# A change to a kernel

A Trainium2 kernel in raw Bass. Each change is traced through the code before it is run; then its result is given, and at the end why.

## The inputs

From the reference program:

~~~python
kernel_name = 'mk_early_fusion_d1_tok_img1024_r4_8daf4b'
~~~

The reference program's inputs, by name, type and shape:

~~~text
x: float32 [32, 3, 96, 96]
txt: float32 [32, 32, 256]
L0_tok_ln1_g: float32 [768]
L0_tok_ln1_b: float32 [768]
L0_tok_W_proj: float32 [768, 256]
L0_tok_b_proj: float32 [256]
L0_tok_ln2_g: float32 [256]
L0_tok_ln2_b: float32 [256]
L0_tok_cls_token: float32 [1, 1, 256]
L0_tok_pos_emb: float32 [1, 37, 256]
L0_attn_q_w: float32 [16, 64, 256]
L0_attn_q_b: float32 [16, 1, 64]
L0_attn_k_w: float32 [16, 64, 256]
L0_attn_k_b: float32 [16, 1, 64]
L0_attn_v_w: float32 [16, 64, 256]
L0_attn_v_b: float32 [16, 1, 64]
L0_attn_l_w: float32 [256, 1024]
L0_attn_l_b: float32 [1, 256]
L0_ffn_w_g: float32 [256, 8]
L0_ffn_c_fc: float32 [8, 256, 1024]
L0_ffn_c_proj: float32 [8, 1024, 256]
~~~

## The kernel

This version passes the check below. Parts that the changes do not touch are left out, as marked.

~~~python
from contextlib import ExitStack
import concourse.bass as bass
from concourse import mybir
F32 = mybir.dt.float32
F32R = mybir.dt.float32r
BF16 = mybir.dt.bfloat16
I32 = mybir.dt.int32
U32 = mybir.dt.uint32
ALU = mybir.AluOpType
ACT = mybir.ActivationFunctionType
AX = mybir.AxisListType.X
BATCH, SEQ, D = 32, 69, 256
NPATCH, NTXT, PD = 36, 32, 768
HEADS, HD = 16, 64
NEXP, FF, TOPK = 8, 1024, 2
TOKENS = BATCH * SEQ
CAP = TOPK * 5 * TOKENS // (4 * NEXP)
CAP += CAP % 2
EPS = 1e-5
SCALE = HD ** -0.5
KD = D // 128
KP = PD // 128
KF = FF // 128
PAIRS = HEADS // 2
PT = BATCH * NPATCH // 128
PIECE = 3 * HEADS * HD // 6
A_LN = 3
PBUF = 5
WARM = 8
BPG = 4
GROUPS = BATCH // BPG
GT = BPG * SEQ
TPG = 3
TR = GT // TPG
TILES = GROUPS * TPG
NQKV = 3 * PAIRS
UNITS = 2 * BPG
BANKS = 4
LEAD = 2
RING = 4
EACH = 2 * BPG
ALL = UNITS * GROUPS
ROW = D + 1 + NEXP
XT = 6
XR = -(-CAP // (2 * XT)) * 2
SIZES = [min(XR, CAP - t * XR) for t in range(XT)]
HALVES = ((0, XT // 2 * XR), (XT // 2 * XR, CAP))
CHOICES = TOPK * NEXP
PARTS = 2
SPOTS = NEXP * PARTS * XT
PICKS = 11
PLACED = 4
SPREAD = 4
FOUND = 4
FAR = 1 << 15
# ... lines 56 to 75 left out
POS_RUNS = runs(0, 1 + NPATCH)
PATCH_RUNS = [patch_runs(p) for p in range(PT)]
def moved(p, last):
    return 16 * sum(len(PATCH_RUNS[i]) for i in range(p, last + 1, 4))
TEXT_RUNS = runs(1 + NPATCH, NTXT)
class Step:
    def __init__(self, i, k=None, span=1):
        self.i, self.k, self.span = i, k, span
# ... lines 84 to 96 left out
def wait(eng, sem, step, f):
    assert step.k is None or f(step.i) >= 0
    if step.k is not None or f(step.i) > 0:
        eng.wait_ge(sem, step.of(f))
def wait_apart(eng, sem, step, f):
    wait(eng, sem, step, f)
    if step.k is not None:
        eng.nop(nofuse=True)
# ... lines 105 to 131 left out
def program(nc, patches, txt, ln1_g, ln1_b, w_proj, b_proj, ln2_g, ln2_b, cls, pos,
            w_qkv, b_qkv, w_l, b_l, w_g, c_fc, c_proj, ident_in, id_parts, out):
    USE = bank_uses()
    x2_dram = nc.dram_tensor("token_rows", (TOKENS, ROW), F32, kind="Internal").ap()
    ctx = ExitStack()
    with ctx:
        def sb(name, shape, dt=F32, stack=ctx):
            return stack.enter_context(nc.sbuf_tensor(name, shape, dt))
        def sem(name):
            return ctx.enter_context(nc.semaphore(name))
        pair = [ctx.enter_context(nc.psum_tensor(f"pair{i}", [128, 2, 512], F32)) for i in range(2)]
        shared = [ctx.enter_context(nc.psum_tensor(f"shared{i}", [128, 512], F32)) for i in range(2)] + [pair[1][:, i, :] for i in range(2)]
        vt_ps = ctx.enter_context(nc.psum_tensor("vt_ps", [128, 512], F32))
        ct_ps = ctx.enter_context(nc.psum_tensor("ct_ps", [128, 512], F32))
        ident = sb("ident", [128, 128])
# ... lines 147 to 192 left out
        wq_hi = sb("wq_hi", [128, KD, NQKV * 128], F32R, bmem)
        wq_lo = sb("wq_lo", [128, KD, NQKV * 128], F32R, bmem)
        wl_hi = sb("wl_hi", [128, PAIRS, D], F32R, bmem)
# ... lines 196 to 216 left out
        b2_sb = sb("b2_sb", [128, D], F32, bmem)
        bp_sb = sb("bp_sb", [2, D], F32, bmem)
        with ExitStack() as amem:
            pT_hi = [sb(f"pT_hi{i}", [128, KP, 128], F32R, amem) for i in range(2)]
            pT_lo = [sb(f"pT_lo{i}", [128, KP, 128], F32R, amem) for i in range(2)]
            a_stat = sb("a_stat", [128, 2, 6], F32, amem)
            a_mv = [sb(f"a_mv{i}", [128, 2], F32, amem) for i in range(4)]
            a_var = [sb(f"a_var{i}", [128, 1], F32, amem) for i in range(4)]
            stat_row = [sb(f"stat_row{i}", [2, 128], F32, amem) for i in range(2)]
            gain_bias = sb("gain_bias", [128, KP, 2], F32, amem)
            sums = sb("sums", [2, D], F32, amem)
            g1_sb = sb("g1_sb", [128, KP], F32, amem)
            b1_sb = sb("b1_sb", [128, KP], F32, amem)
        flat0 = raw0[:, :]
        wq_raw = raw1[:, :].rearrange("p (k n) -> p k n", k=KD)
        wl_raw = flat0[:, 0:PAIRS * D].rearrange("p (k n) -> p k n", k=PAIRS)
        at = PAIRS * D
        wp_raw = flat0[:, at:at + KP * D].rearrange("p (k n) -> p k n", k=KP)
# ... lines 235 to 237 left out
        wp_hi = ctx0[0][:, :, :].rearrange("p c n -> p (c n)")[:, 0:KP * D].rearrange("p (k n) -> p k n", k=KP)
        wp_lo = ctx0[1][:, :, :].rearrange("p c n -> p (c n)")[:, 0:KP * D].rearrange("p (k n) -> p k n", k=KP)
        with ExitStack() as smem:
            xT_hi = [sb(f"xT_hi{i}", [128, KD, GT], F32R, smem) for i in range(2)]
            xT_lo = [sb(f"xT_lo{i}", [128, KD, GT], F32R, smem) for i in range(2)]
            expo = [sb(f"expo{i}", [SEQ, EACH, SEQ], F32, smem) for i in range(2)]
            vals = [sb(f"vals{i}", [SEQ, EACH, HD], F32, smem) for i in range(2)]
            top = sb("top", [SEQ, EACH], F32, smem)
            zsum = sb("zsum", [SEQ, EACH], F32, smem)
            zinv = sb("zinv", [SEQ, EACH], F32, smem)
            x2T = raw1[:, KD * GT:2 * KD * GT].rearrange("p (k n) -> p k n", k=KD)
            xn = sb("xn", [TR, TPG, D], F32, smem)
            n_stat = sb("n_stat", [TR, TPG, 6], F32, smem)
            n_mv = sb("n_mv", [TR, TPG, 2], F32, smem)
            n_rs = sb("n_rs", [TR, TPG], F32, smem)
            m_stat = sb("m_stat", [TR, TPG, 6], F32, smem)
            m_mv = sb("m_mv", [TR, TPG, 2], F32, smem)
            m_rs = sb("m_rs", [TR, TPG], F32, smem)
        bmem.close()
        with ExitStack() as cmem:
            raw_fc = sb("raw_fc", [128, KD, FF], F32, cmem)
# ... lines 259 to 269 left out
        s_const, s_wp, s_gain, s_bp, s_small, s_wll, s_pos, s_ident, s_class, s_text = (
            sem(n) for n in ("s_const", "s_wp", "s_gain", "s_bp", "s_small", "s_wll", "s_pos", "s_ident", "s_class", "s_text"))
        s_wql = [sem(f"s_wql{i}") for i in range(6)]
        s_patch = [sem(f"s_patch{i}") for i in range(PBUF)]
        s_rows = [sem(f"s_rows{i}") for i in range(4)]
        s_zeros, s_half, s_masks, s_n_rs, s_m_rs = (
            sem(n) for n in ("s_zeros", "s_half", "s_masks", "s_n_rs", "s_m_rs"))
        s_a_ln, s_a_std, s_z_rs, s_turned, s_stat, s_pT, s_pT_hi, s_pT_lo, s_z, s_z1, s_z_ln, s_zmul, s_zrow = (
            sem(n) for n in ("s_a_ln", "s_a_std", "s_z_rs", "s_turned", "s_stat", "s_pT", "s_pT_hi", "s_pT_lo", "s_z", "s_z1", "s_z_ln",
                             "s_zmul", "s_zrow"))
        s_wp_hi, s_wp_lo, s_wq_hi, s_wq_lo, s_wq_lo2, s_wl_hi, s_wl_lo, s_gb, s_cs, s_sums = (
            sem(n) for n in ("s_wp_hi", "s_wp_lo", "s_wq_hi", "s_wq_lo", "s_wq_lo2", "s_wl_hi", "s_wl_lo", "s_gb", "s_cs", "s_sums"))
# ... lines 282 to 295 left out
        s_xg = [[sem(f"s_xg{i}_{h}") for h in range(2)] for i in range(2)]
        s_xe, s_xe_hi, s_xe_lo, s_mid, s_gelu, s_act_hi, s_act_lo, s_y, s_yrow, s_added = (
            sem(n) for n in ("s_xe", "s_xe_hi", "s_xe_lo", "s_mid", "s_gelu", "s_act_hi", "s_act_lo", "s_y", "s_yrow", "s_added"))
        y_banks = [shared[0], shared[1], pair[0][:, 0, :], pair[0][:, 1, :], shared[0], shared[1]]
        def use(kind, step, shift, c):
            bank = USE[(kind, step.i + shift, c)][0]
            return bank, lambda i: USE[(kind, i + shift, c)][1]
        def f32(ap):
            return ap.bitcast(F32)
# ... lines 305 to 392 left out
            sp.wait_ge(s_added, 16 * XT * NEXP)
        @block.gpsimd
        def _(pool):
            pool.memset(half[:, :], -0.5).then_inc(s_half, 1)
            pool.memset(plus_half[:, :], 0.5).then_inc(s_half, 1)
            pool.memset(bp_sb[:, :], 0.0).then_inc(s_bp, 1)
            pool.memset(part_of[:, :], 1.0 / D).then_inc(s_part_of, 1)
            pool.memset(pos_sb[:, :, :], 0.0).then_inc(s_zeros, 1)
            pool.memset(ones[:, :], 1.0).then_inc(s_masks, 1)
            pool.memset(tri[:, :], 1.0).then_inc(s_masks, 1)
            pool.memset(minus1[:, :], -1.0).then_inc(s_masks, 1)
            pool.wait_ge(s_masks, 3)
            pool.affine_select(out=tri[:, :], in_=tri[:, :], compare_op=ALU.is_gt, fill=0.0, base=0,
                               pattern=[[1, TR]], channel_multiplier=-1).then_inc(s_masks, 1)
# ... lines 407 to 426 left out
            def add_positions(st, shift):
                g = st.of(lambda i: i + shift)
                r = rows[:, g * TPG:(g + 1) * TPG, 0:D] if st.k is None else rows[:, bass.ds(g * TPG, TPG), 0:D]
                pool.tensor_tensor(r, r, pos_sb[:, :, :], ALU.add).then_inc(s_h, 1)
            def root_patches(i):
                pool.wait_ge(s_a_ln, A_LN * (i + 1))
                pool.tensor_tensor(a_mv[i % 4][:, 1:2], a_var[i % 4][:, :], plus_half[:, :], ALU.pow).then_inc(s_a_std, 1)
            def root_rows(i):
                pool.wait_ge(s_z_ln, 3 * (i + 1))
                pool.tensor_tensor(z_rs[i % 2][:, :], z_rs[i % 2][:, :], half[:, 0:1], ALU.pow).then_inc(s_z_rs, 1)
            def shift_rows(i):
                z = z_row[i % 4][:, :]
                pool.wait_ge(s_zmul, i + 1)
                pool.tensor_tensor(z, z, b2_sb[:, :], ALU.add).then_inc(s_zrow, 1)
            def low_wq(n):
                w = slice(n * PIECE, (n + 1) * PIECE)
                pool.wait_ge(s_wq_hi, n + 1)
                pool.tensor_tensor(wq_lo[:, 0, w], wq_raw[:, 0, w], f32(wq_hi[:, 0, w]), ALU.subtract).then_inc(s_wq_lo, 1)
            def rows_here(last):
                for p in range(4):
                    pool.wait_ge(s_rows[p], moved(p, last))
            def root_in(st, shift):
                root(n_rs[:, :], st, s_n_ln, lambda i: 3 * (i + shift + 1), s_n_rs)
# ... lines 450 to 456 left out
            for i in range(PT):
                if i + 2 < PT:
                    root_patches(i + 2)
                if i >= 1:
                    shift_rows(i - 1)
                if 1 <= i <= 6:
                    low_wq(i - 1)
                root_rows(i)
                if i == 5:
                    pool.wait_ge(s_pos, 16 * len(POS_RUNS))
                    pool.wait_ge(s_class, 16 * BPG)
                    pool.wait_ge(s_text, 16 * len(TEXT_RUNS))
                    rows_here(1)
                    add_positions(Step(0), 0)
                if i == 7:
                    root_in(Step(0), 0)
            shift_rows(PT - 1)
            def root_mid(st, shift):
                if st.i + shift >= 1:
                    wait_apart(pool, s_sent, st, lambda i: 16 * (i + shift))
                root(m_rs[:, :], st, s_m_ln, lambda i: 3 * (i + shift + 1), s_m_rs)
                g = st.of(lambda i: i + shift)
                t = slice(g * TPG, (g + 1) * TPG) if st.k is None else bass.ds(g * TPG, TPG)
                pool.tensor_copy(sent[:, :, D:D + 1].bitcast(I32), ids[:, t, :]).then_inc(s_ids, 1)
            def weigh(st, shift):
                def before(n):
                    wait(pool, s_prob, st, lambda i: 6 * (i + shift) + n)
                wait(pool, s_pick, st, lambda i: PICKS * (i + shift + 1))
                pool.tensor_tensor(gap[:, :], best[:, 1, :], best[:, 0, :], ALU.subtract).then_inc(s_gap, 1)
                wait(pool, s_egap, st, lambda i: i + shift + 1)
                pool.tensor_tensor(denom[:, :], e_gap[:, :], minus1[0:TR, :], ALU.subtract).then_inc(s_prob, 1)
                before(1)
                pool.tensor_tensor(prob[:, 0, :], denom[:, :], minus1[0:TR, :], ALU.pow).then_inc(s_prob, 1)
                before(2)
                pool.tensor_tensor(prob[:, 1, :], prob[:, 0, :], e_gap[:, :], ALU.mult).then_inc(s_prob, 1)
                before(3)
                for k in range(TOPK):
                    pool.tensor_tensor(part[:, k, :, :], chosen[:, :, k, :],
                                       prob[:, k, :].unsqueeze(2).broadcast_to([TR, TPG, NEXP]), ALU.mult).then_inc(s_prob, 1)
                before(5)
                pool.tensor_tensor(sent[:, :, D + 1:], part[:, 0, :, :], part[:, 1, :, :], ALU.add).then_inc(s_prob, 1)
            def store_x2(st, shift):
                wait(pool, s_prob, st, lambda i: 6 * (i + shift + 1))
                wait(pool, s_ids, st, lambda i: i + shift + 1)
                wait_apart(pool, s_x2, st, lambda i: i + shift + 1)
                g = st.of(lambda i: i + shift)
                pool.dma_start(x2_tile[:, bass.ds(g * TPG, TPG), :], sent[:, :, :]).then_inc(s_sent, 16)
# ... lines 504 to 526 left out
            def weigh_last():
# ... lines 528 to 538 left out
                for k in range(TOPK):
                    pool.tensor_tensor(part[:, k, :, :], chosen[:, :, k, :],
                                       prob[:, k, :].unsqueeze(2).broadcast_to([TR, TPG, NEXP]), ALU.mult).then_inc(s_prob, 1)
                before(2)
                pool.tensor_tensor(sent[:, :, D + 1:], part[:, 0, :, :], part[:, 1, :, :], ALU.add).then_inc(s_prob, 1)
            def stage_b(g):
                if g >= 2:
                    spread(Step(g), -2)
                if g + 1 < GROUPS:
                    root_in(Step(g), 1)
                if g + 2 < GROUPS:
                    add_positions(Step(g), 2)
                if g == 0:
                    pool.wait_ge(s_masks, 13)
                    pool.wait_ge(s_parts, 16)
                if g >= 1:
                    root_mid(Step(g), -1)
                    weigh(Step(g), -1)
                    store_x2(Step(g), -1)
            rows_here(2)
            add_positions(Step(0), 1)
            rows_here(PT - 1)
            for g in range(GROUPS):
                stage_b(g)
            pool.wait_ge(s_h2, GROUPS - 3)
            for i in range(2):
                pool.memset(xg[i][:, :, :], 0.0).then_inc(s_zeros, 1)
            pool.wait_ge(s_zeros, 3)
            pool.memset(xg[0][:, :, D:D + 1].bitcast(I32), FAR).then_inc(s_blank, 1)
            spread(Step(GROUPS), -2)
# ... lines 569 to 598 left out
        def _(act):
            def high_patches(i):
                act.wait_ge(s_pT, i + 1)
                if i >= 2:
                    act.wait_ge(s_z, i - 1)
                for h in range(2):
                    act.activation(pT_hi[i % 2][:, 3 * h:3 * h + 3, :],
                                   pair[i % 2][:, h, 0:384].rearrange("p (k n) -> p k n", k=3), ACT.Copy).then_inc(s_pT_hi, 1)
            def put_stats(i):
                act.wait_ge(s_turned, i + 1)
                if i >= 2:
                    act.wait_ge(s_z, i - 1)
                act.activation(stat_row[i % 2][:, :], vt_ps[0:2, 0:128], ACT.Copy).then_inc(s_stat, 1)
            def scale_rows(i):
                z = z_row[i % 4][:, :]
                act.wait_ge(s_z1, i + 1)
                act.wait_ge(s_z_rs, i + 1)
                act.activation(z, z, ACT.Copy, scale=z_rs[i % 2][:, 0:1]).then_inc(s_zmul, 1)
            def high_wq(n):
                w = slice(n * PIECE, (n + 1) * PIECE)
                act.wait_ge(s_wql[n], 16)
                act.activation(wq_hi[:, :, w], wq_raw[:, :, w], ACT.Copy).then_inc(s_wq_hi, 1)
            high_patches(0)
            act.wait_ge(s_gain, 32)
            act.wait_ge(s_wp, 16)
            for k in range(KP):
                act.activation(wp_hi[:, k, :], wp_raw[:, k, :], ACT.Copy, scale=g1_sb[:, k:k + 1]).then_inc(s_wp_hi, 1)
            for i in range(PT):
                if i + 1 < PT:
                    high_patches(i + 1)
                put_stats(i)
                if i >= 1:
                    scale_rows(i - 1)
                if i < 6:
                    high_wq(i)
                if i >= PT - 2:
                    act.wait_ge(s_wll, 16)
                    w = slice((i - PT + 2) * 4, (i - PT + 3) * 4)
                    act.activation(wl_hi[:, w, :], wl_raw[:, w, :], ACT.Copy).then_inc(s_wl_hi, 1)
            scale_rows(PT - 1)
            def put_qkv(m, j):
                bank, nth = USE[("qkv", m, j)]
                act.wait_ge(s_full[bank], nth)
                c = 3 * (m % UNITS) + j
                act.activation(qkv[m % RING][:, j, :], shared[bank][:, 0:GT], ACT.Identity,
                               bias=bq_sb[:, c:c + 1]).then_inc(s_free[bank], 1)
            def put_xT(st, shift, blocks=range(KD)):
                for c in blocks:
                    bank, nth = use("xt", st, shift, c)
                    wait(act, s_full[bank], st, nth)
                    act.activation(xT_hi[(st.i + shift) % 2][:, c, :], shared[bank][:, 0:GT], ACT.Copy).then_inc(s_xT_hi, 1)
            def put_exp(st, u):
                n = lambda i: UNITS * i + u + 1
                wait(act, s_sub, st, lambda i: n(i) + 1)
                e = expo[(u + 1) % 2][:, :, :]
                act.activation(e, e, ACT.Exp, scale=SCALE).then_inc(s_exp, 1)
# ... lines 655 to 666 left out
            def put_x2T(st, shift):
                for c in range(KD):
                    bank, nth = use("x2t", st, shift, c)
                    wait(act, s_full[bank], st, nth)
                    act.activation(x2T[:, c, :], shared[bank][:, 0:GT], ACT.Copy).then_inc(s_free[bank], 1)
            act.wait_ge(s_const, 48)
            put_xT(Step(0), 0)
            for m in range(LEAD):
                for j in range(3):
                    put_qkv(m, j)
            put_exp(Step(-1), UNITS - 1)
            def take_rows():
                act.wait_ge(s_m_ln, 3 * (GROUPS - 1) + 1)
                for n, (a, b) in enumerate(((0, 1), (1, TPG))):
                    bank, nth = USE[("ytr", GROUPS - 1, n)]
                    copied = act.activation(h2[:, a:b, :], shared[bank][0:TR, 0:(b - a) * D].rearrange("p (t d) -> p t d", d=D),
                                            ACT.Copy).then_inc(s_free[bank], 1)
                bank, nth = USE[("ytr", GROUPS - 1, 0)]
                act.wait_ge(s_free[bank], nth)
                bank, nth = USE[("ytr", GROUPS - 1, 1)]
                act.wait_ge(s_free[bank], nth)
                act.sem_inc(s_h2, 1)
            def unit(m):
                g, u = divmod(m, UNITS)
                if m >= 1:
                    put_ctx(Step((m - 1) // UNITS), (m - 1) % UNITS)
                if g >= 1 and u in (1, 3):
                    put_y(Step(g), -1, range(u // 2, u // 2 + 1))
                if g + 1 < GROUPS and u == 5:
                    put_xT(Step(g), 1)
                if g >= 1 and u == 5:
                    put_x2T(Step(g), -1)
                if m + LEAD < ALL:
                    put_qkv(m + LEAD, 0)
                    put_qkv(m + LEAD, 1)
                if m + 1 < ALL:
                    put_exp(Step(g), u)
                if m + LEAD < ALL:
                    put_qkv(m + LEAD, 2)
                if g >= 1 and u == 7:
                    put_gap(Step(g), -1)
# ... lines 708 to 748 left out
        def _(dve):
            def norm_patches(i):
                dve.wait_ge(s_patch[i % PBUF], 16 * (i // PBUF + 1))
                x = patch[i % PBUF]
                for h in range(2):
                    stats = dve.bn_stats(a_stat[:, h, :], x[:, h * 384:(h + 1) * 384])
                stats.then_inc(s_a_ln, 1)
                if i >= 4:
                    dve.wait_ge(s_turned, i - 3)
                dve.wait_ge(s_a_ln, A_LN * i + 1)
                dve.bn_aggr(a_mv[i % 4][:, :], a_stat[:, :, :].rearrange("p a b -> p (a b)")).then_inc(s_a_ln, 1)
                dve.wait_ge(s_a_ln, A_LN * i + 2)
                dve.tensor_scalar(a_var[i % 4][:, :], a_mv[i % 4][:, 1:2], EPS, None, ALU.add).then_inc(s_a_ln, 1)
            def low_patches(i):
                for h in range(2):
                    dve.wait_ge(s_pT_hi, 2 * i + h + 1)
                    dve.tensor_tensor(pT_lo[i % 2][:, 3 * h:3 * h + 3, :],
                                      pair[i % 2][:, h, 0:384].rearrange("p (k n) -> p k n", k=3),
                                      f32(pT_hi[i % 2][:, 3 * h:3 * h + 3, :]), ALU.subtract).then_inc(s_pT_lo, 1)
            def norm_z(i):
                p = i % 2
                z = z_row[i % 4][:, :]
                raw = shared[p][:, 0:D]
                dve.wait_ge(s_z, i + 1)
                dve.bn_stats(z_stat[:, :], raw).then_inc(s_z_ln, 1)
                dve.wait_ge(s_z_ln, 3 * i + 1)
                dve.bn_aggr(z_mv[p][:, :], z_stat[:, :]).then_inc(s_z_ln, 1)
                dve.wait_ge(s_z_ln, 3 * i + 2)
                if i >= 2:
                    dve.wait_ge(s_zmul, i - 1)
                dve.scalar_tensor_tensor(z_rs[p][:, :], a_var[i % 4][:, :], EPS, z_mv[p][:, 1:2], ALU.mult, ALU.add).then_inc(s_z_ln, 1)
                dve.wait_ge(s_small, 32)
                if i >= 4:
                    dve.wait_ge(s_rows[i % 4], moved(i % 4, i - 4))
                dve.scalar_tensor_tensor(z, raw, z_mv[p][:, 0:1], g2_sb[:, :], ALU.subtract, ALU.mult).then_inc(s_z1, 1)
# ... lines 784 to 788 left out
            def norm_in(st, shift):
                src = rows_of(st, shift)
                wait(dve, s_h, st, lambda i: i + shift + 1)
                for t in range(TPG):
                    stats = dve.bn_stats(n_stat[:, t, :], src[t])
                stats.then_inc(s_n_ln, 1)
                wait_apart(dve, s_n_ln, st, lambda i: 3 * (i + shift) + 1)
                for t in range(TPG):
                    stats = dve.bn_aggr(n_mv[:, t, :], n_stat[:, t, :])
                stats.then_inc(s_n_ln, 1)
                wait(dve, s_n_ln, st, lambda i: 3 * (i + shift) + 2)
                dve.tensor_scalar(n_rs[:, :], n_mv[:, :, 1], EPS, None, ALU.add).then_inc(s_n_ln, 1)
            def low_wl(h):
                dve.wait_ge(s_wl_hi, h + 1)
                w = slice(h * PAIRS // 2, (h + 1) * PAIRS // 2)
                dve.tensor_tensor(wl_lo[:, w, :], wl_raw[:, w, :], f32(wl_hi[:, w, :]), ALU.subtract).then_inc(s_wl_lo, 1)
            def norm_in_end(st, shift):
                src = rows_of(st, shift)
                wait(dve, s_n_rs, st, lambda i: i + shift + 1)
                for t in range(TPG):
                    done = dve.tensor_scalar(xn[:, t, :], src[t], n_mv[:, t, 0:1], n_rs[:, t:t + 1],
                                             ALU.subtract, ALU.mult)
                done.then_inc(s_xn, 1)
            norm_patches(0)
            low_patches(0)
            dve.wait_ge(s_gain, 32)
            dve.tensor_scalar(gain_bias[:, :, 0], g1_sb[:, :], -1.0, None, ALU.mult).then_inc(s_gb, 1)
            dve.tensor_copy(gain_bias[:, :, 1], b1_sb[:, :]).then_inc(s_gb, 1)
            for k in range(KP):
                dve.wait_ge(s_wp_hi, k + 1)
                dve.scalar_tensor_tensor(wp_lo[:, k, :], wp_raw[:, k, :], g1_sb[:, k:k + 1], f32(wp_hi[:, k, :]),
                                         ALU.mult, ALU.subtract).then_inc(s_wp_lo, 1)
            norm_patches(1)
            for i in range(PT):
                if i + 1 < PT:
                    low_patches(i + 1)
                if i == 0:
                    dve.wait_ge(s_cs, 1)
                    dve.wait_ge(s_bp, 17)
                    dve.tensor_tensor(sums[:, :], ct_ps[0:2, 0:D], bp_sb[:, :], ALU.add).then_inc(s_sums, 1)
                if i + 2 < PT:
                    norm_patches(i + 2)
                if 1 <= i <= 6:
                    w = slice((i - 1) * PIECE, i * PIECE)
                    dve.wait_ge(s_wq_hi, i)
                    dve.tensor_tensor(wq_lo[:, 1, w], wq_raw[:, 1, w], f32(wq_hi[:, 1, w]), ALU.subtract).then_inc(s_wq_lo2, 1)
                if i == 7:
                    norm_in(Step(0), 0)
                norm_z(i)
            norm_in_end(Step(0), 0)
            def low_xT(st, shift):
                for c in range(KD):
                    bank, nth = use("xt", st, shift, c)
                    wait(dve, s_xT_hi, st, lambda i: KD * (i + shift) + c + 1)
                    dve.tensor_tensor(xT_lo[(st.i + shift) % 2][:, c, :], shared[bank][:, 0:GT],
                                      f32(xT_hi[(st.i + shift) % 2][:, c, :]), ALU.subtract)\
                        .then_inc(s_xT_lo, 1)
                    dve.wait_ge(s_xT_lo, st.of(lambda i: KD * (i + shift) + c + 1))
                    dve.sem_inc(s_free[bank], 1)
            def take_max(st, u):
                sc = pair[0][0:SEQ, :, 0:GT].rearrange("s e (q k) -> s e q k", k=SEQ)
                tp = top[:, :].rearrange("s (e q) -> s e q", e=2)
                ex = expo[u % 2][:, :, :].rearrange("s (e q) k -> s e q k", e=2)
                wait(dve, s_score, st, lambda i: UNITS * i + u + 1)
                dve.tensor_reduce(tp, sc, AX, ALU.max).then_inc(s_top, 1)
                wait(dve, s_top, st, lambda i: UNITS * i + u + 1)
                wait(dve, s_ctx, st, lambda i: UNITS * i + u - 1)
                dve.tensor_tensor(ex, sc, tp.unsqueeze(3).broadcast_to([SEQ, 2, BPG, SEQ]), ALU.subtract)\
                    .then_inc(s_sub, 1)
# ... lines 858 to 897 left out
            def residual(st, shift):
                g = st.of(lambda i: i + shift)
                parts = ((0, 1), (1, TPG))
                for n, (a, b) in enumerate(parts):
                    bank, nth = use("ytr", st, shift, n)
                    wait(dve, s_full[bank], st, nth)
                    src = rows[:, g * TPG + a:g * TPG + b, 0:D] if st.k is None else rows[:, bass.ds(g * TPG + a, b - a), 0:D]
                    dve.tensor_tensor(h2[:, a:b, :], shared[bank][0:TR, 0:(b - a) * D].rearrange("p (t d) -> p t d", d=D),
                                      src, ALU.add).then_inc(s_free[bank], 1)
# ... lines 907 to 997 left out
            def add_table(st, shift):
                bank, nth = use("table", st, shift, 0)
                wait(dve, s_full[bank], st, nth)
                flat = table[:, :, :, :].rearrange("p c n s -> p (c n s)")
                dve.tensor_tensor(flat, flat, shared[bank][0:XR, 0:TOPK * SPOTS], ALU.add).then_inc(s_free[bank], 1)
            low_xT(Step(0), 0)
            take_max(Step(0), 0)
            def unit(m):
                g, u = divmod(m, UNITS)
                st = Step(g)
                more, before = g + 1 < GROUPS, g >= 1
                if m == 0:
                    dve.wait_ge(s_masks, 13)
                if u == 2 and g == 0:
                    middle_gates()
# ... lines 1013 to 1023 left out
                    norm_in(st, 1)
                if u == 1 and more:
                    norm_in_end(st, 1)
                if u in (2, 4) and g == 0:
                    low_wl(u // 2 - 1)
                if u == 3 and before:
                    residual(st, -1)
# ... lines 1031 to 1129 left out
        def _(pe):
            def three(dst, terms, first=True, last=True):
                for n, (l_hi, l_lo, r_hi, r_lo) in enumerate(terms):
                    pe.matmul(dst, l_hi, r_hi, start=(first and n == 0), stop=False)
                    pe.matmul(dst, l_hi, r_lo, start=False, stop=False)
                    done = pe.matmul(dst, l_lo, r_hi, start=False, stop=(last and n == len(terms) - 1))
                return done
            def turn_patches(i):
                pe.wait_ge(s_patch[i % PBUF], 16 * (i // PBUF + 1))
                if i >= 2:
                    pe.wait_ge(s_pT_lo, 2 * (i - 1))
                for k in range(KP):
                    done = pe.transpose(pair[i % 2][:, k // 3, k % 3 * 128:(k % 3 + 1) * 128],
                                        patch[i % PBUF][:, k * 128:(k + 1) * 128], ident[:, :])
                done.then_inc(s_pT, 1)
            def turn_stats(i):
                pe.wait_ge(s_a_std, i + 1)
                if i >= 1:
                    pe.wait_ge(s_stat, i)
                pe.transpose(vt_ps[0:2, 0:128], a_mv[i % 4][:, :], ident[:, :]).then_inc(s_turned, 1)
            def warm(n):
                for _ in range(n):
                    pe.matmul(ct_ps[:, 0:D], wp_hi[:, 0, 0:128], wp_hi[:, 0, :], start=True, stop=True)
            def project(i):
                p = i % 2
                if i == 0:
                    pe.wait_ge(s_wp, 16)
                    pe.wait_ge(s_wp_lo, KP)
                pe.wait_ge(s_pT_lo, 2 * (i + 1))
                if i >= 2:
                    pe.wait_ge(s_z1, i - 1)
                three(shared[p][:, 0:D], [(pT_hi[p][:, k, :], pT_lo[p][:, k, :], wp_hi[:, k, :], wp_lo[:, k, :])
                                          for k in range(KP)], last=False)
                if i == 0:
                    pe.wait_ge(s_gb, 2)
                    for k in range(KP):
                        done = pe.matmul(ct_ps[0:2, 0:D], gain_bias[:, k, :], wp_raw[:, k, :], start=(k == 0), stop=(k == KP - 1))
                    done.then_inc(s_cs, 1)
                    pe.wait_ge(s_sums, 1)
                pe.wait_ge(s_stat, i + 1)
                pe.matmul(shared[p][:, 0:D], stat_row[p][:, :], sums[:, :], start=False, stop=True).then_inc(s_z, 1)
            pe.wait_ge(s_ident, 16)
            turn_patches(0)
            turn_patches(1)
            turn_stats(0)
            for i in range(PT):
                if i >= 1:
                    if i + 1 < PT:
                        turn_patches(i + 1)
                    turn_stats(i)
                project(i)
                if 1 <= i < PT - 1:
                    warm(WARM)
            def free(st, kind, shift, c):
                bank, nth = use(kind, st, shift, c)
                wait(pe, s_free[bank], st, lambda i: nth(i) - 1)
                return bank
# ... lines 1187 to 1191 left out
            def turn_x(st, shift, blocks=range(KD)):
                wait(pe, s_xn, st, lambda i: i + shift + 1)
                for c in blocks:
                    bank = free(st, "xt", shift, c)
                    for t in range(TPG):
                        done = pe.transpose(shared[bank][:, t * TR:(t + 1) * TR], xn[:, t, c * 128:(c + 1) * 128],
                                            ident[0:TR, 0:TR])
                    done.then_inc(s_full[bank], 1)
            def project_qkv(m, j):
                g, u = divmod(m, UNITS)
                if u == 0 and j == 0:
                    pe.wait_ge(s_xT_lo, KD * (g + 1))
                bank, nth = USE[("qkv", m, j)]
                if nth > 1:
                    pe.wait_ge(s_free[bank], nth - 1)
                w = slice((3 * u + j) * 128, (3 * u + j + 1) * 128)
                x_hi, x_lo = xT_hi[g % 2], xT_lo[g % 2]
                three(shared[bank][:, 0:GT], [(wq_hi[:, k, w], wq_lo[:, k, w], x_hi[:, k, :], x_lo[:, k, :])
                                              for k in range(KD)]).then_inc(s_full[bank], 1)
# ... lines 1211 to 1319 left out
                        done = pe.matmul(shared[bank][0:XR, k * SPOTS:(k + 1) * SPOTS], in_row[:, c, :],
                                         in_spot[:, c, :, :].rearrange("p e s -> p (e s)"), start=(t == 0), stop=(t == TPG - 1))
                done.then_inc(s_full[bank], 1)
            pe.wait_ge(s_z1, PT)
            turn_x(Step(0), 0)
            pe.wait_ge(s_wq_lo, 6)
            pe.wait_ge(s_wq_lo2, 6)
            for m in range(LEAD):
                for j in range(3):
                    project_qkv(m, j)
                    if (m, j) == (1, 0):
                        score(0)
            pe.wait_ge(s_const, 48)
            pe.wait_ge(s_masks, 5)
            def unit(m):
                g, u = divmod(m, UNITS)
                st = Step(g)
                more, before, blocks = g + 1 < GROUPS, g >= 1, m + LEAD < ALL
                if m >= 1:
                    context(Step((m - 1) // UNITS), (m - 1) % UNITS)
                turn_values(m)
                if m + 1 < ALL:
                    score(m + 1)
                if u == 5 and before:
                    turn_x2(st, -1)
                if u == 6 and before:
                    logit(st, -1, "x2t", x2T, wg_sb)
                if u == 7 and before:
                    count(st, -1)
                if blocks:
                    project_qkv(m + LEAD, 0)
                    project_qkv(m + LEAD, 1)
                if u == 3 and before:
                    turn_y(st, -1)
                if blocks:
                    project_qkv(m + LEAD, 2)
                if u in (0, 2) and before:
                    project_out(g - 1, u // 2)
                if u == 1 and g >= 2:
                    tabulate(st, -2)
                if u == 1 and g == 0:
                    average_gates()
                if u == 4 and more:
                    turn_x(st, 1)
# ... lines 1364 to 1426 left out
def kernel(x, txt, L0_tok_ln1_g, L0_tok_ln1_b, L0_tok_W_proj, L0_tok_b_proj, L0_tok_ln2_g, L0_tok_ln2_b,
# ... lines 1428 to 1432 left out
    def blocks(w):
        return np.asarray(w).reshape(PAIRS, 128, -1)
    TOKEN_NO = np.arange(TOKENS).reshape(TILES, TR).T
# ... lines 1436 to 1453 left out
    for name, a in inputs.items():
        arrays[name] = np.ascontiguousarray(a)
        args[name] = nc.dram_tensor(name, arrays[name].shape, mybir.dt.from_np(arrays[name].dtype), kind="ExternalInput").ap()
    out = nc.dram_tensor("out", (TOKENS, D), F32, kind="ExternalOutput").ap()
# ... lines 1458 to 1461 left out
~~~

## The check

Each version is built for the chip and then run in the instruction-level simulator with its race detector on. The run must end, and the outputs must be finite and agree with the reference within bounds. A version can fail by a data race, a semaphore race, a deadlock, NaN or inf, wrong values, a read of memory that it has not written, or a refusal by the build. The simulator fills memory that was never written with NaN and refuses most reads of bytes that still belong to an earlier tile. The race detector takes semaphore waits and drains, with what follows from them, as order. Queue order serves between TensorE's matmuls and transposes, except in the row-tile case below; on another engine it does not order a compute instruction's write after an earlier compute instruction's read, whatever the distance. It also counts as data races, when nothing orders them, two engines on one PSUM bank and 32-partition quadrant, reads included; two matmuls from different row tiles of one tiling mode into one bank and quadrant; and two Pool instructions in which different Q7 cores both read or both write the same 16 partitions, the cores being counted from each operand's start partition. A wait on an engine's compute instruction covers its earlier compute instructions. Most reads of SBUF or PSUM bytes last written under another tensor's name are refused, padding included.

## Change 1, to the kernel above

~~~diff
--- before.py
+++ after.py
@@ -26,7 +26,8 @@
 PIECE = 3 * HEADS * HD // 6
 A_LN = 3
 PBUF = 5
-WARM = 8
+WARM = 4
+NOW = 3
 BPG = 4
 GROUPS = BATCH // BPG
 GT = BPG * SEQ
@@ -140,7 +141,8 @@
         def sem(name):
             return ctx.enter_context(nc.semaphore(name))
         pair = [ctx.enter_context(nc.psum_tensor(f"pair{i}", [128, 2, 512], F32)) for i in range(2)]
-        shared = [ctx.enter_context(nc.psum_tensor(f"shared{i}", [128, 512], F32)) for i in range(2)] + [pair[1][:, i, :] for i in range(2)]
+        lone = [ctx.enter_context(nc.psum_tensor(f"lone{i}", [128, 512], F32)) for i in range(2)]
+        shared = [pair[1][:, 0, :], pair[1][:, 1, :], lone[1], lone[0]]
         vt_ps = ctx.enter_context(nc.psum_tensor("vt_ps", [128, 512], F32))
         ct_ps = ctx.enter_context(nc.psum_tensor("ct_ps", [128, 512], F32))
         ident = sb("ident", [128, 128])
@@ -217,8 +219,8 @@
         b2_sb = sb("b2_sb", [128, D], F32, bmem)
         bp_sb = sb("bp_sb", [2, D], F32, bmem)
         with ExitStack() as amem:
-            pT_hi = [sb(f"pT_hi{i}", [128, KP, 128], F32R, amem) for i in range(2)]
-            pT_lo = [sb(f"pT_lo{i}", [128, KP, 128], F32R, amem) for i in range(2)]
+            pT_hi0 = sb("pT_hi0", [128, KP, 128], F32R, amem)
+            pT_lo0 = sb("pT_lo0", [128, KP, 128], F32R, amem)
             a_stat = sb("a_stat", [128, 2, 6], F32, amem)
             a_mv = [sb(f"a_mv{i}", [128, 2], F32, amem) for i in range(4)]
             a_var = [sb(f"a_var{i}", [128, 1], F32, amem) for i in range(4)]
@@ -227,6 +229,9 @@
             sums = sb("sums", [2, D], F32, amem)
             g1_sb = sb("g1_sb", [128, KP], F32, amem)
             b1_sb = sb("b1_sb", [128, KP], F32, amem)
+            pT_hi = [pT_hi0, sb("pT_hi1", [128, KP, 128], F32R, amem)]
+            pT_lo = [pT_lo0, sb("pT_lo1", [128, KP, 128], F32R, amem)]
+            spin = sb("spin", [128, D], BF16, amem)
         flat0 = raw0[:, :]
         wq_raw = raw1[:, :].rearrange("p (k n) -> p k n", k=KD)
         wl_raw = flat0[:, 0:PAIRS * D].rearrange("p (k n) -> p k n", k=PAIRS)
@@ -238,21 +243,21 @@
         wp_hi = ctx0[0][:, :, :].rearrange("p c n -> p (c n)")[:, 0:KP * D].rearrange("p (k n) -> p k n", k=KP)
         wp_lo = ctx0[1][:, :, :].rearrange("p c n -> p (c n)")[:, 0:KP * D].rearrange("p (k n) -> p k n", k=KP)
         with ExitStack() as smem:
-            xT_hi = [sb(f"xT_hi{i}", [128, KD, GT], F32R, smem) for i in range(2)]
-            xT_lo = [sb(f"xT_lo{i}", [128, KD, GT], F32R, smem) for i in range(2)]
             expo = [sb(f"expo{i}", [SEQ, EACH, SEQ], F32, smem) for i in range(2)]
             vals = [sb(f"vals{i}", [SEQ, EACH, HD], F32, smem) for i in range(2)]
             top = sb("top", [SEQ, EACH], F32, smem)
             zsum = sb("zsum", [SEQ, EACH], F32, smem)
             zinv = sb("zinv", [SEQ, EACH], F32, smem)
+            m_stat = sb("m_stat", [TR, TPG, 6], F32, smem)
+            m_mv = sb("m_mv", [TR, TPG, 2], F32, smem)
+            m_rs = sb("m_rs", [TR, TPG], F32, smem)
+            xT_hi = [sb(f"xT_hi{i}", [128, KD, GT], F32R, smem) for i in range(2)]
+            xT_lo = [sb(f"xT_lo{i}", [128, KD, GT], F32R, smem) for i in range(2)]
             x2T = raw1[:, KD * GT:2 * KD * GT].rearrange("p (k n) -> p k n", k=KD)
             xn = sb("xn", [TR, TPG, D], F32, smem)
             n_stat = sb("n_stat", [TR, TPG, 6], F32, smem)
             n_mv = sb("n_mv", [TR, TPG, 2], F32, smem)
             n_rs = sb("n_rs", [TR, TPG], F32, smem)
-            m_stat = sb("m_stat", [TR, TPG, 6], F32, smem)
-            m_mv = sb("m_mv", [TR, TPG, 2], F32, smem)
-            m_rs = sb("m_rs", [TR, TPG], F32, smem)
         bmem.close()
         with ExitStack() as cmem:
             raw_fc = sb("raw_fc", [128, KD, FF], F32, cmem)
@@ -272,8 +277,8 @@
         s_wql = [sem(f"s_wql{i}") for i in range(6)]
         s_patch = [sem(f"s_patch{i}") for i in range(PBUF)]
         s_rows = [sem(f"s_rows{i}") for i in range(4)]
-        s_zeros, s_half, s_masks, s_n_rs, s_m_rs = (
-            sem(n) for n in ("s_zeros", "s_half", "s_masks", "s_n_rs", "s_m_rs"))
+        s_spin, s_zeros, s_half, s_masks, s_n_rs, s_m_rs = (
+            sem(n) for n in ("s_spin", "s_zeros", "s_half", "s_masks", "s_n_rs", "s_m_rs"))
         s_a_ln, s_a_std, s_z_rs, s_turned, s_stat, s_pT, s_pT_hi, s_pT_lo, s_z, s_z1, s_z_ln, s_zmul, s_zrow = (
             sem(n) for n in ("s_a_ln", "s_a_std", "s_z_rs", "s_turned", "s_stat", "s_pT", "s_pT_hi", "s_pT_lo", "s_z", "s_z1", "s_z_ln",
                              "s_zmul", "s_zrow"))
@@ -296,7 +301,7 @@
         s_xg = [[sem(f"s_xg{i}_{h}") for h in range(2)] for i in range(2)]
         s_xe, s_xe_hi, s_xe_lo, s_mid, s_gelu, s_act_hi, s_act_lo, s_y, s_yrow, s_added = (
             sem(n) for n in ("s_xe", "s_xe_hi", "s_xe_lo", "s_mid", "s_gelu", "s_act_hi", "s_act_lo", "s_y", "s_yrow", "s_added"))
-        y_banks = [shared[0], shared[1], pair[0][:, 0, :], pair[0][:, 1, :], shared[0], shared[1]]
+        y_banks = [lone[0], lone[1], pair[0][:, 0, :], pair[0][:, 1, :], lone[0], lone[1]]
         def use(kind, step, shift, c):
             bank = USE[(kind, step.i + shift, c)][0]
             return bank, lambda i: USE[(kind, i + shift, c)][1]
@@ -393,6 +398,7 @@
             sp.wait_ge(s_added, 16 * XT * NEXP)
         @block.gpsimd
         def _(pool):
+            pool.memset(spin[:, :], 1.0).then_inc(s_spin, 1)
             pool.memset(half[:, :], -0.5).then_inc(s_half, 1)
             pool.memset(plus_half[:, :], 0.5).then_inc(s_half, 1)
             pool.memset(bp_sb[:, :], 0.0).then_inc(s_bp, 1)
@@ -459,18 +465,23 @@
                     root_patches(i + 2)
                 if i >= 1:
                     shift_rows(i - 1)
-                if 1 <= i <= 6:
+                if 1 <= i <= NOW:
                     low_wq(i - 1)
                 root_rows(i)
-                if i == 5:
+                if i == 4:
                     pool.wait_ge(s_pos, 16 * len(POS_RUNS))
                     pool.wait_ge(s_class, 16 * BPG)
                     pool.wait_ge(s_text, 16 * len(TEXT_RUNS))
                     rows_here(1)
                     add_positions(Step(0), 0)
+                if i == 5:
+                    root_in(Step(0), 0)
                 if i == 7:
-                    root_in(Step(0), 0)
+                    rows_here(2)
+                    add_positions(Step(0), 1)
             shift_rows(PT - 1)
+            for n in range(NOW, 5):
+                low_wq(n)
             def root_mid(st, shift):
                 if st.i + shift >= 1:
                     wait_apart(pool, s_sent, st, lambda i: 16 * (i + shift))
@@ -546,6 +557,9 @@
                     spread(Step(g), -2)
                 if g + 1 < GROUPS:
                     root_in(Step(g), 1)
+                if g == 0:
+                    low_wq(5)
+                    rows_here(PT - 1)
                 if g + 2 < GROUPS:
                     add_positions(Step(g), 2)
                 if g == 0:
@@ -555,9 +569,6 @@
                     root_mid(Step(g), -1)
                     weigh(Step(g), -1)
                     store_x2(Step(g), -1)
-            rows_here(2)
-            add_positions(Step(0), 1)
-            rows_here(PT - 1)
             for g in range(GROUPS):
                 stage_b(g)
             pool.wait_ge(s_h2, GROUPS - 3)
@@ -618,24 +629,6 @@
                 w = slice(n * PIECE, (n + 1) * PIECE)
                 act.wait_ge(s_wql[n], 16)
                 act.activation(wq_hi[:, :, w], wq_raw[:, :, w], ACT.Copy).then_inc(s_wq_hi, 1)
-            high_patches(0)
-            act.wait_ge(s_gain, 32)
-            act.wait_ge(s_wp, 16)
-            for k in range(KP):
-                act.activation(wp_hi[:, k, :], wp_raw[:, k, :], ACT.Copy, scale=g1_sb[:, k:k + 1]).then_inc(s_wp_hi, 1)
-            for i in range(PT):
-                if i + 1 < PT:
-                    high_patches(i + 1)
-                put_stats(i)
-                if i >= 1:
-                    scale_rows(i - 1)
-                if i < 6:
-                    high_wq(i)
-                if i >= PT - 2:
-                    act.wait_ge(s_wll, 16)
-                    w = slice((i - PT + 2) * 4, (i - PT + 3) * 4)
-                    act.activation(wl_hi[:, w, :], wl_raw[:, w, :], ACT.Copy).then_inc(s_wl_hi, 1)
-            scale_rows(PT - 1)
             def put_qkv(m, j):
                 bank, nth = USE[("qkv", m, j)]
                 act.wait_ge(s_full[bank], nth)
@@ -669,11 +662,31 @@
                     bank, nth = use("x2t", st, shift, c)
                     wait(act, s_full[bank], st, nth)
                     act.activation(x2T[:, c, :], shared[bank][:, 0:GT], ACT.Copy).then_inc(s_free[bank], 1)
+            high_patches(0)
+            act.wait_ge(s_gain, 32)
+            act.wait_ge(s_wp, 16)
+            for k in range(KP):
+                act.activation(wp_hi[:, k, :], wp_raw[:, k, :], ACT.Copy, scale=g1_sb[:, k:k + 1]).then_inc(s_wp_hi, 1)
+            for i in range(PT):
+                if i + 1 < PT:
+                    high_patches(i + 1)
+                put_stats(i)
+                if i == PT - 1:
+                    put_xT(Step(0), 0)
+                if i >= 1:
+                    scale_rows(i - 1)
+                if i < 6:
+                    high_wq(i)
+                if i >= PT - 2:
+                    act.wait_ge(s_wll, 16)
+                    w = slice((i - PT + 2) * 4, (i - PT + 3) * 4)
+                    act.activation(wl_hi[:, w, :], wl_raw[:, w, :], ACT.Copy).then_inc(s_wl_hi, 1)
             act.wait_ge(s_const, 48)
-            put_xT(Step(0), 0)
             for m in range(LEAD):
                 for j in range(3):
                     put_qkv(m, j)
+                if m == 0:
+                    scale_rows(PT - 1)
             put_exp(Step(-1), UNITS - 1)
             def take_rows():
                 act.wait_ge(s_m_ln, 3 * (GROUPS - 1) + 1)
@@ -768,7 +781,7 @@
             def norm_z(i):
                 p = i % 2
                 z = z_row[i % 4][:, :]
-                raw = shared[p][:, 0:D]
+                raw = lone[p][:, 0:D]
                 dve.wait_ge(s_z, i + 1)
                 dve.bn_stats(z_stat[:, :], raw).then_inc(s_z_ln, 1)
                 dve.wait_ge(s_z_ln, 3 * i + 1)
@@ -809,33 +822,6 @@
                     done = dve.tensor_scalar(xn[:, t, :], src[t], n_mv[:, t, 0:1], n_rs[:, t:t + 1],
                                              ALU.subtract, ALU.mult)
                 done.then_inc(s_xn, 1)
-            norm_patches(0)
-            low_patches(0)
-            dve.wait_ge(s_gain, 32)
-            dve.tensor_scalar(gain_bias[:, :, 0], g1_sb[:, :], -1.0, None, ALU.mult).then_inc(s_gb, 1)
-            dve.tensor_copy(gain_bias[:, :, 1], b1_sb[:, :]).then_inc(s_gb, 1)
-            for k in range(KP):
-                dve.wait_ge(s_wp_hi, k + 1)
-                dve.scalar_tensor_tensor(wp_lo[:, k, :], wp_raw[:, k, :], g1_sb[:, k:k + 1], f32(wp_hi[:, k, :]),
-                                         ALU.mult, ALU.subtract).then_inc(s_wp_lo, 1)
-            norm_patches(1)
-            for i in range(PT):
-                if i + 1 < PT:
-                    low_patches(i + 1)
-                if i == 0:
-                    dve.wait_ge(s_cs, 1)
-                    dve.wait_ge(s_bp, 17)
-                    dve.tensor_tensor(sums[:, :], ct_ps[0:2, 0:D], bp_sb[:, :], ALU.add).then_inc(s_sums, 1)
-                if i + 2 < PT:
-                    norm_patches(i + 2)
-                if 1 <= i <= 6:
-                    w = slice((i - 1) * PIECE, i * PIECE)
-                    dve.wait_ge(s_wq_hi, i)
-                    dve.tensor_tensor(wq_lo[:, 1, w], wq_raw[:, 1, w], f32(wq_hi[:, 1, w]), ALU.subtract).then_inc(s_wq_lo2, 1)
-                if i == 7:
-                    norm_in(Step(0), 0)
-                norm_z(i)
-            norm_in_end(Step(0), 0)
             def low_xT(st, shift):
                 for c in range(KD):
                     bank, nth = use("xt", st, shift, c)
@@ -1000,7 +986,37 @@
                 wait(dve, s_full[bank], st, nth)
                 flat = table[:, :, :, :].rearrange("p c n s -> p (c n s)")
                 dve.tensor_tensor(flat, flat, shared[bank][0:XR, 0:TOPK * SPOTS], ALU.add).then_inc(s_free[bank], 1)
-            low_xT(Step(0), 0)
+            def low_wq(n):
+                w = slice(n * PIECE, (n + 1) * PIECE)
+                dve.wait_ge(s_wq_hi, n + 1)
+                dve.tensor_tensor(wq_lo[:, 1, w], wq_raw[:, 1, w], f32(wq_hi[:, 1, w]), ALU.subtract).then_inc(s_wq_lo2, 1)
+            norm_patches(0)
+            low_patches(0)
+            dve.wait_ge(s_gain, 32)
+            dve.tensor_scalar(gain_bias[:, :, 0], g1_sb[:, :], -1.0, None, ALU.mult).then_inc(s_gb, 1)
+            dve.tensor_copy(gain_bias[:, :, 1], b1_sb[:, :]).then_inc(s_gb, 1)
+            for k in range(KP):
+                dve.wait_ge(s_wp_hi, k + 1)
+                dve.scalar_tensor_tensor(wp_lo[:, k, :], wp_raw[:, k, :], g1_sb[:, k:k + 1], f32(wp_hi[:, k, :]),
+                                         ALU.mult, ALU.subtract).then_inc(s_wp_lo, 1)
+            norm_patches(1)
+            dve.wait_ge(s_cs, 1)
+            dve.wait_ge(s_bp, 17)
+            dve.tensor_tensor(sums[:, :], vt_ps[0:2, D:2 * D], bp_sb[:, :], ALU.add).then_inc(s_sums, 1)
+            for i in range(PT):
+                if i + 1 < PT:
+                    low_patches(i + 1)
+                if i + 2 < PT:
+                    norm_patches(i + 2)
+                if 1 <= i <= NOW:
+                    low_wq(i - 1)
+                if i == 5:
+                    norm_in(Step(0), 0)
+                if i == 6:
+                    norm_in_end(Step(0), 0)
+                if i == PT - 1:
+                    low_xT(Step(0), 0)
+                norm_z(i)
             take_max(Step(0), 0)
             def unit(m):
                 g, u = divmod(m, UNITS)
@@ -1024,7 +1040,9 @@
                     norm_in(st, 1)
                 if u == 1 and more:
                     norm_in_end(st, 1)
-                if u in (2, 4) and g == 0:
+                if m + NOW < 6:
+                    low_wq(m + NOW)
+                if u in (3, 5) and g == 0:
                     low_wl(u // 2 - 1)
                 if u == 3 and before:
                     residual(st, -1)
@@ -1150,36 +1168,28 @@
             def warm(n):
                 for _ in range(n):
                     pe.matmul(ct_ps[:, 0:D], wp_hi[:, 0, 0:128], wp_hi[:, 0, :], start=True, stop=True)
+            def spin_up(n):
+                for _ in range(n):
+                    pe.matmul(ct_ps[:, 0:D], spin[:, 0:128], spin[:, :], start=True, stop=True)
+            def sum_weights():
+                pe.wait_ge(s_wp, 16)
+                pe.wait_ge(s_gb, 2)
+                for k in range(KP):
+                    done = pe.matmul(vt_ps[0:2, D:2 * D], gain_bias[:, k, :], wp_raw[:, k, :], start=(k == 0), stop=(k == KP - 1))
+                done.then_inc(s_cs, 1)
             def project(i):
                 p = i % 2
                 if i == 0:
-                    pe.wait_ge(s_wp, 16)
                     pe.wait_ge(s_wp_lo, KP)
                 pe.wait_ge(s_pT_lo, 2 * (i + 1))
                 if i >= 2:
                     pe.wait_ge(s_z1, i - 1)
-                three(shared[p][:, 0:D], [(pT_hi[p][:, k, :], pT_lo[p][:, k, :], wp_hi[:, k, :], wp_lo[:, k, :])
+                three(lone[p][:, 0:D], [(pT_hi[p][:, k, :], pT_lo[p][:, k, :], wp_hi[:, k, :], wp_lo[:, k, :])
                                           for k in range(KP)], last=False)
                 if i == 0:
-                    pe.wait_ge(s_gb, 2)
-                    for k in range(KP):
-                        done = pe.matmul(ct_ps[0:2, 0:D], gain_bias[:, k, :], wp_raw[:, k, :], start=(k == 0), stop=(k == KP - 1))
-                    done.then_inc(s_cs, 1)
                     pe.wait_ge(s_sums, 1)
                 pe.wait_ge(s_stat, i + 1)
-                pe.matmul(shared[p][:, 0:D], stat_row[p][:, :], sums[:, :], start=False, stop=True).then_inc(s_z, 1)
-            pe.wait_ge(s_ident, 16)
-            turn_patches(0)
-            turn_patches(1)
-            turn_stats(0)
-            for i in range(PT):
-                if i >= 1:
-                    if i + 1 < PT:
-                        turn_patches(i + 1)
-                    turn_stats(i)
-                project(i)
-                if 1 <= i < PT - 1:
-                    warm(WARM)
+                pe.matmul(lone[p][:, 0:D], stat_row[p][:, :], sums[:, :], start=False, stop=True).then_inc(s_z, 1)
             def free(st, kind, shift, c):
                 bank, nth = use(kind, st, shift, c)
                 wait(pe, s_free[bank], st, lambda i: nth(i) - 1)
@@ -1201,6 +1211,12 @@
                 g, u = divmod(m, UNITS)
                 if u == 0 and j == 0:
                     pe.wait_ge(s_xT_lo, KD * (g + 1))
+                if g == 0 and j == 0:
+                    ready = -(-(u + 1) * 3 * 128 // PIECE)
+                    pe.wait_ge(s_wq_lo, ready)
+                    pe.wait_ge(s_wq_lo2, ready)
+                if m == 0 and j < 2:
+                    pe.wait_ge(s_z1, PT - 1 + j)
                 bank, nth = USE[("qkv", m, j)]
                 if nth > 1:
                     pe.wait_ge(s_free[bank], nth - 1)
@@ -1320,10 +1336,25 @@
                         done = pe.matmul(shared[bank][0:XR, k * SPOTS:(k + 1) * SPOTS], in_row[:, c, :],
                                          in_spot[:, c, :, :].rearrange("p e s -> p (e s)"), start=(t == 0), stop=(t == TPG - 1))
                 done.then_inc(s_full[bank], 1)
-            pe.wait_ge(s_z1, PT)
-            turn_x(Step(0), 0)
-            pe.wait_ge(s_wq_lo, 6)
-            pe.wait_ge(s_wq_lo2, 6)
+            pe.wait_ge(s_spin, 1)
+            spin_up(16)
+            pe.wait_ge(s_ident, 16)
+            turn_patches(0)
+            spin_up(8)
+            sum_weights()
+            turn_patches(1)
+            turn_stats(0)
+            spin_up(4)
+            for i in range(PT):
+                if i >= 1:
+                    if i + 1 < PT:
+                        turn_patches(i + 1)
+                    turn_stats(i)
+                if i == PT - 1:
+                    turn_x(Step(0), 0)
+                project(i)
+                if 1 <= i <= NOW:
+                    warm(WARM)
             for m in range(LEAD):
                 for j in range(3):
                     project_qkv(m, j)
~~~

### Trace

1. Diff, in order.
 - WARM 8→4, NOW=3.
 - PSUM: `lone` takes the two single banks; `shared` becomes `pair[1]` halves, `lone[1]`, `lone[0]`; `y_banks` names `lone`.
 - amem reordered, with `spin` added; smem reordered.
 - `s_spin` added, with a Pool memset of `spin`.
 - Pool: `low_wq` split, `add_positions`/`root_in` earlier, `rows_here` moved.
 - ACT: prologue moved down; `put_xT(Step(0), 0)` in trip PT-1; `scale_rows(PT - 1)` after `put_qkv(0, *)`.
 - DVE: prologue moved down; `sums` taken from `vt_ps[0:2, D:2 * D]` before the loop; `norm_in` at 5, its end at 6, `low_xT` at 8; `low_wq` at units 0..2; `low_wl` at u 3, 5.
 - PE: `spin_up`, `sum_weights` into `vt_ps`, `project` into `lone`, `turn_x` at trip 8, `wq_lo` and `s_z1` waits moved into `project_qkv`.

2. Bank alias. PT = 32·36/128 = 9, so patch 8 uses `pair[0]`, and `pair[1]` was last used for patch 7. Could `turn_x` write `pair[1]` while ACT or DVE still reads it? `project(7)` did `pe.wait_ge(s_pT_lo, 2 * (i + 1))`, that is 16, which DVE's `low_patches(7)` provides after ACT's `s_pT_hi`. If "xt" takes banks 0 and 1 (bank_uses is left out), that wait closes it. For `lone`, `project_qkv(0, 0)` waits `s_z1` 8 (`norm_z(7)`, `lone[1]` = shared[2]) and `project_qkv(0, 1)` waits 9 (`lone[0]` = shared[3]). That fits qkv taking banks 2 and 3 next.

3. SBUF overlay. Does an early `xT_hi[0]` land on live amem bytes?
 - amem: `pT_hi0`, `pT_lo0` end at 6144; `a_stat` 6192; `a_mv` 6224; `a_var` 6240; `stat_row` 7264; `gain_bias` 7312; `sums` 8336; `g1`, `b1` 8384; `pT_hi1` 11456; `pT_lo1` 14528; `spin` 15040.
 - smem: `expo` 4416; `vals` 8512; `top`, `zsum`, `zinv` 8608; `m_*` 8716; then `xT_hi0` to 10924, `xT_hi1` 13132, `xT_lo0` 15340, `xT_lo1` 17548; `xn` above.

 So `xT_hi0` and `xT_lo0` cover only `pT_hi1`, `pT_lo1` and `spin`. Padding each tensor to 32 bytes gives 8768 against 8640, still clear. PE's last use of those is `project(7)`, earlier on its queue than `turn_x`, whose `s_full` ACT awaits, and DVE awaits `s_xT_hi`. `xn`, written at trip 6, lies above 15040. `expo[0]` waits on `s_score`, after `project(8)`.

4. Order of the pulled-forward rows. Pool trip 4: `shift_rows(3)`, `root_rows(4)`, `rows_here(1)`, then `s_h` 1. DVE trip 5 `norm_in` waits for `s_h` 1, then runs `norm_z(5)`; Pool trip 5 `root_rows(5)` needs that `norm_z(5)`, then `root_in`; DVE trip 6 waits for `s_n_rs` 1. No cycle appears. Group 1 covers patch rows 144..287, patches 1 and 2, matching `rows_here(2)`; group 2 comes after `rows_here(PT-1)`.

5. Trip 8. PE: `turn_stats(8)`, `turn_x`, `project(8)`. ACT: `put_stats(8)`, `put_xT`, `scale_rows(7)`. DVE: `low_xT`, `norm_z(8)`. `project(8)` needs `s_pT_lo` 18 (trip 7), `s_z1` 7 and `s_stat` 9, all earlier than `low_xT`. It moves on.

6. `wq_lo`. PIECE = 512, so `ready` for u = 0..7 is 1, 2, 3, 3, 4, 5, 6, 6. The loops give 3 by trip 3. PE unit 2 projects m = 4 and needs 4, which DVE unit 0 and Pool's tail loop give. Unit 3 needs 5 (DVE unit 1), and unit 4 needs 6 (DVE unit 2, and Pool in `stage_b(0)` after `root_in(Step(0), 1)`). Counts agree.

7. `spin`: Pool writes it, `pe.wait_ge(s_spin, 1)` precedes the read, and BF16 matmuls go to fp32 `ct_ps`. Legal. `ct_ps` now has only PE writing it in the printed prologue.

8. `vt_ps` now has two purposes in one 2 KiB bank: columns 0..127 for `turn_stats`, 256..511 for the weight sums, both on partitions 0..1, quadrant 0. The Trainium skill's PSUM page says two engines on one bank and quadrant collide even at disjoint columns, reads with reads included. So what orders DVE's read against the others?
 - PE issues `sum_weights()` (`s_cs` 1), `turn_patches(1)`, `turn_stats(0)`, `spin_up(4)`, then `project(0)`.
 - DVE after `s_gb` 2: six `wp_lo` instructions, each behind `s_wp_hi`, then `norm_patches(1)`, then `dve.wait_ge(s_cs, 1)`, `s_bp`, then the read of `vt_ps[0:2, D:2 * D]` with `s_sums`.

9. Is `turn_stats(0)` held until that read ends? Its waits are `pe.wait_ge(s_a_std, i + 1)` = 1 and, for i ≥ 1 only, `s_stat`. `s_a_std` 1 comes from `root_patches(0)`, which waits for `s_a_ln` 3, given by `norm_patches(0)`, long before `sums`. `turn_patches(1)` waits only for the patch DMA, since i < 2. Pool's lines just before the loop are left out, but no printed `root_patches` wait concerns `s_sums`. The only printed wait on it, `pe.wait_ge(s_sums, 1)`, sits inside `project(0)`, after `turn_stats(0)`. So the transpose may write the bank while DVE reads it.

10. Could the read be ordered after the transpose instead? DVE's waits by then are `s_cs` 1 (before `turn_stats(0)` on the PE queue), `s_bp` 17, the patches, `s_gain`, `s_wp_hi` and its own `s_a_ln`. None is `s_turned`: in `norm_patches` that wait is under `if i >= 4`. The pair is unordered both ways.

11. ACT as well: `put_stats(0)` waits only for `s_turned` 1 and reads `vt_ps[0:2, 0:128]`, after `high_patches(1)`, which needs `s_pT` 2. Neither needs `s_sums`, and DVE's read does not await `s_stat`. So ACT and DVE are a second unordered pair. From trip 1, `turn_stats(1)` follows `project(0)`'s `s_sums` wait, so only the first round is exposed.

12. Remaining places: average_gates, middle_gates, the tail's use of banks, raw1's other users and cmem's layout are left out and are not judged. The prologue waits show no deadlock: `s_gb` needs `low_patches(0)`, which needs `turn_patches(0)`, issued before `sum_weights()`.

13. Weighing: the single certain fault is the unordered PE write (and ACT read) against DVE's `sums` read in the `vt_ps` bank, quadrant 0, at the start of the run. The detector judges by ordering, and none exists in the printed lines. The forecast is a data race through a PSUM bank conflict.

Verdict before the run: it fails with a data race (chance of passing: 6 in 100).

### Result

The version failed with a data race.

~~~text
PsumBankConflict: PSUM bank conflict (core 0): DVE READ(vt_ps) and the earlier PE WRITE(vt_ps) both use PSUM bank 6, partitions 0-31, and nothing orders them: the earlier instruction is PE instruction #43 and engine DVE is only synchronized with PE instructions through #36.
Prior Instruction I-4468 :  PE Matmult wait:S[s_a_std]>=1 out=[dt.float32@vt_ps_set:[[512, 2], [1, 128]]] in=[dt.float32@ident_set:[[128, 128], [1, 128]], dt.float32@a_mv0_set:[[2, 128], [1, 2]]] start_tensor_calc=True stop_tensor_calc=True is_transpose=True tile_size=(128, 32) tile_position=(0, 0)  update:S[s_turned]++1
Current Instruction I-2066 : DVE TensorTensor wait:S[s_bp]>=17 out=[dt.float32@sums_set:[[256, 2], [1, 256]]] in=[dt.float32@vt_ps_set+256:[[512, 2], [1, 256]], dt.float32@bp_sb_set:[[256, 2], [1, 256]]] op=AluOpType.add  update:S[s_sums]++1
~~~

## Trying a fix

Step 9 found it: PE #43, `turn_stats(0)`, writes `vt_ps` (bank 6) while DVE, synchronized only through #36, reads `sums`' input. Step 11's ACT pair shares it. The sums need another bank; `lone[1]` is idle until `project(1)`, behind the `s_sums` wait, whereas `ct_ps` meets `spin_up(4)`.

~~~diff
--- before.py
+++ after.py
@@ -1003,5 +1003,5 @@
             dve.wait_ge(s_cs, 1)
             dve.wait_ge(s_bp, 17)
-            dve.tensor_tensor(sums[:, :], vt_ps[0:2, D:2 * D], bp_sb[:, :], ALU.add).then_inc(s_sums, 1)
+            dve.tensor_tensor(sums[:, :], lone[1][0:2, 0:D], bp_sb[:, :], ALU.add).then_inc(s_sums, 1)
             for i in range(PT):
                 if i + 1 < PT:
@@ -1176,5 +1176,5 @@
                 pe.wait_ge(s_gb, 2)
                 for k in range(KP):
-                    done = pe.matmul(vt_ps[0:2, D:2 * D], gain_bias[:, k, :], wp_raw[:, k, :], start=(k == 0), stop=(k == KP - 1))
+                    done = pe.matmul(lone[1][0:2, 0:D], gain_bias[:, k, :], wp_raw[:, k, :], start=(k == 0), stop=(k == KP - 1))
                 done.then_inc(s_cs, 1)
             def project(i):
~~~

DVE reads `lone[1]` after `s_cs` 1, and PE next writes it in `project(1)`, behind the `s_sums` wait in `project(0)`. That group begins with `start=True`, so no old sum is added. `vt_ps` keeps only transposes and ACT reads, ordered by `s_turned` and `s_stat`. No wait is added, so no deadlock arises from the patch. The remaining risk is a second fault in left-out gates, bank uses or overlays, which the early stop would have hidden. Chance of passing: 80 in 100.

The patched version passed the check.

The run confirms that the conflict is gone and that no second fault follows in the simulator; the patched version was not run on a chip. The patch cures the fault: `vt_ps` no longer takes the sums, and no wait is added. What the try says of the transposes and ACT reads on `vt_ps` holds for the printed prologue; later uses of that bank may lie in left-out lines. It gives up no part of the change. A wait on `s_sums` before `turn_stats(0)` would also order the accesses, but would hold that transpose behind DVE's add. The pass also covers the left-out lines that the forecast named as a risk.

## Why change 1 failed

The deciding rule is in the message and on the Trainium skill's PSUM page: two engines may not be in one bank and quadrant at once, disjoint columns included. That page measures real collisions, with an error and wrong data, so a chip is exposed whenever the two overlap (not run there). Before the change, the sums were in `ct_ps`, and `pe.wait_ge(s_sums, 1)` came before the next write there.

The trace in hindsight. Steps 8 to 10 decided it: same bank, no `s_sums` wait before `turn_stats(0)`, no `s_turned` wait before the add. One list is short. Step 10's "DVE's waits by then are" leaves out `s_pT_hi` 1 and 2 from `low_patches(0)`; those depend on `turn_patches(0)`, which PE issues before `sum_weights()`, so the finding stands.

Step 11's second pair, ACT's `put_stats(0)` read against DVE's, was not the one reported; the patched version lacks it, since DVE's read left `vt_ps`. Steps 2 and 9 leaned partly on left-out lines (the bank table, Pool's lines before its loop). The patched version's pass bears out, in the simulator, that steps 2 to 7 were right to close the overlay, bank and deadlock doubts.

To carry over. When a result is moved into a PSUM bank that already has another use, check the order of every engine's access to that bank and quadrant, disjoint columns included. A wait that stays in a later function no longer guards writes issued before it.
